# A change to a kernel

A Trainium2 kernel in Tile for eight cores. Each change is traced through the code before it is run; then its result is given, and at the end why.

## The inputs

From the reference program:

~~~python
kernel_name = 'mk_metaformer_d1_conv_nchw256_r2_8085ef'
_drawn_inputs = setup_float32
def setup_float32(seed: int=0):
    np.random.seed(seed)
    _w = jnp.asarray
    def _rec_inputs():
        import jax
        import jax.numpy as jnp
        _gk = jax.random.key(0)
        x = -0.0005153 + 1.001 * jax.random.normal(jax.random.fold_in(_gk, 1), (4, 128, 56, 56), jnp.float32)
        return x
    x = _rec_inputs()
    def _L0_conv_setup():
        import jax, jax.numpy as jnp
        import numpy as np
        B, C, G, K, S, P, R = (4, 128, 16, 7, 1, 3, 4)
        H = W = 56
        key = jax.random.key(0)
        k1, k2, k3 = jax.random.split(key, 3)
        x = jax.random.normal(k1, (B, C, H, W), jnp.float32)
        reduce_w = jax.random.normal(k2, (C // R, C), jnp.float32) * 0.05
        reduce_b = jnp.zeros((C // R,), jnp.float32)
        span_w = jax.random.normal(k3, (K * K * G, C // R), jnp.float32) * 0.05
        span_b = jnp.zeros((K * K * G,), jnp.float32)
        return {'x': x, 'reduce_w': reduce_w, 'reduce_b': reduce_b, 'span_w': span_w, 'span_b': span_b}
    _L0_conv_all = _L0_conv_setup()
    _L0_conv_in = {k: v for k, v in _L0_conv_all.items() if k in ('reduce_w', 'reduce_b', 'span_w', 'span_b')}
    del _L0_conv_all
    def _L0_ffn_setup():
        import jax, jax.numpy as jnp
        import numpy as np
        N_EXPERTS = 8
        TOP_K = 2
        key = jax.random.key(0)
        ks = jax.random.split(key, 5)
        B, T, C, E, H = (8, 1024, 128, 8, 341)
        scale = 1.0 / np.sqrt(C)
        return {'x': jax.random.normal(ks[0], (B, T, C), dtype=jnp.float32), 'router_w': jax.random.normal(ks[1], (E, C), dtype=jnp.float32) * scale, 'w1': jax.random.normal(ks[2], (E, H, C), dtype=jnp.float32) * scale, 'w2': jax.random.normal(ks[3], (E, C, H), dtype=jnp.float32) * (1.0 / np.sqrt(H)), 'w3': jax.random.normal(ks[4], (E, H, C), dtype=jnp.float32) * scale}
    _L0_ffn_all = _L0_ffn_setup()
    _L0_ffn_in = {k: v for k, v in _L0_ffn_all.items() if k in ('router_w', 'w1', 'w2', 'w3')}
    del _L0_ffn_all
    return {'x': x, 'L0_conv_reduce_w': _L0_conv_in['reduce_w'], 'L0_conv_reduce_b': _L0_conv_in['reduce_b'], 'L0_conv_span_w': _L0_conv_in['span_w'], 'L0_conv_span_b': _L0_conv_in['span_b'], 'L0_ffn_router_w': _L0_ffn_in['router_w'], 'L0_ffn_w1': _L0_ffn_in['w1'], 'L0_ffn_w2': _L0_ffn_in['w2'], 'L0_ffn_w3': _L0_ffn_in['w3']}
def setup_float32(seed=0):
    import zlib
    import numpy as np
    out = dict(_drawn_inputs(seed))
    spreads = {'L0_conv_reduce_b': (0.0, 0.1), 'L0_conv_span_b': (0.0, 0.1)}
    factors = {}
    for name, (base, spread) in spreads.items():
        noise = np.random.default_rng([zlib.crc32(name.encode()), seed]).standard_normal(out[name].shape)
        drawn = base * np.exp(spread * noise) if base else spread * noise
        out[name] = jnp.asarray(drawn.astype(out[name].dtype))
    for name, factor in factors.items():
        out[name] = (out[name] * factor).astype(out[name].dtype)
    return out
def setup_inputs():
    return {k: jnp.asarray(v).astype(jnp.bfloat16) for k, v in setup_float32(0).items()}
~~~

## The kernel

This version passes the check below.

~~~python
from contextlib import ExitStack
import concourse.bass as bass
from concourse import mybir
from concourse.kernels.custom_comms.operand import get_peer_info
from concourse.libnrt import ArmIdentity
DT = mybir.dt
AF = mybir.ActivationFunctionType
ALU = mybir.AluOpType
AX = mybir.AxisListType
BF, F32, F16 = DT.bfloat16, DT.float32, DT.float16
C, W, NE, HH = 128, 56, 8, 341
HC = 114
TOK = 784
CAP = 288
NS = NE * CAP
GC = 768
YP = 786
GA = 5
NA, NB = GA * CAP, (NE - GA) * CAP
MAGIC = 12582912.0
NT, TP = 7, 112
def input_shard_spec():
    return {"x": (("core_a", "core_b"), None, None, None)}
def kernel(tc, ins, outs):
    nc = tc.nc
    x = ins["x"]
    rw, rb = ins["L0_conv_reduce_w"], ins["L0_conv_reduce_b"]
    sw, sbias = ins["L0_conv_span_w"], ins["L0_conv_span_b"]
    wr, w1, w2, w3 = (ins["L0_ffn_" + n] for n in ("router_w", "w1", "w2", "w3"))
    out = outs[0]
    EN = mybir.EngineType
    T = {"P": 0.0, "A": 0.0, "D": 0.0, "G": 0.0}
    ready, used, banks = {}, {}, []
    def cost(key, op, n, out, quad):
        if key == "P":
            return max(25.0, n / 1.8) / (4 if quad else 1)
        if key == "A":
            return n / 1.2 + 60
        if key == "D":
            return (n / 1.85 if out.dtype == F16 and n > 300 else n / 0.96) + 70
        if n == NT:
            return 1460
        return n * 1.39 + 90 if op == "indirect_copy" else n / 0.6 + 100
    def track(key, op, a, k):
        if op not in ("matmul", "transpose", "activation", "memset", "reciprocal", "scalar_tensor_tensor", "tensor_copy",
                      "tensor_reduce", "tensor_scalar", "tensor_tensor", "indirect_copy"):
            return
        o = k.get("out", a[0])
        i = [v for v in list(a) + list(k.values()) if isinstance(v, bass.AP) and v is not o]
        n = o.free_size() if key == "P" else max([o.free_size()] + [v.free_size() for v in i if key == "D"])
        t = max([T[key], used.get("slot " + o.name, 0.0)] + [ready.get(v.name, 0.0) for v in i])
        T[key] = t + cost(key, op, n, o, "tile_position" in k and o.partition_size() == 32)
        ready[o.name] = T[key] + 110
        for v in [o] + i:
            used[v.name] = max(used.get(v.name, 0.0), T[key])
    class Timed:
        def __init__(self, eng, key):
            self.eng, self.key = eng, key
        def __getattr__(self, op):
            f = getattr(self.eng, op)
            if not callable(f):
                return f
            def call(*a, **k):
                track(self.key, op, a, k)
                return f(*a, **k)
            return call
    class NC:
        vector, scalar, tensor, gpsimd = Timed(nc.vector, "D"), Timed(nc.scalar, "A"), Timed(nc.tensor, "P"), Timed(nc.gpsimd, "G")
        sync = nc.sync
    def evac(o, i, cols, eng=None):
        if eng is None:
            t = ready.get(i.name, 0.0)
            eng = "A" if max(T["A"], t) + cols / 1.2 + 60 <= max(T["D"], t) + cols / 0.96 + 70 else "D"
        if eng == "A":
            NC.scalar.activation(o, i, AF.Copy)
        else:
            NC.vector.tensor_copy(o, i)
    def when(d):
        d = d() if callable(d) else d
        return 1e9 if d is None else d if isinstance(d, float) else ready.get(d[:].name, 0.0)
    def sched(*streams):
        live = list(streams)
        while live:
            best = None
            for g, bonus in live:
                key, deps = want.get(id(g)) or ("P", ())
                now = max(T["P"], T["A"], T["D"])
                if key == "P":
                    now = max(T["P"], now - 600)
                t = max(0.0, max([when(d) for d in deps] or [0.0]) - now - bonus)
                if best is None or t < best[0]:
                    best = t, g, bonus
            g = best[1]
            v = next(g, "end")
            if v == "end":
                live.remove(best[1:])
            else:
                want[id(g)] = (v[0], v[1:]) if v else None
    want = {}
    def merge(a, b, na=1, nb=1):
        live = [a, b]
        while live[0] is not None or live[1] is not None:
            for i, n in ((0, na), (1, nb)):
                for _ in range(n):
                    if live[i] is not None and next(live[i], "end") == "end":
                        live[i] = None
    def limit(g, n):
        for _ in range(n):
            yield next(g)
    def chain(*gens):
        for g in gens:
            yield from g
    def merge_gen(a, b):
        live = [a, b]
        while live:
            for g in list(live):
                if next(g, "end") == "end":
                    live.remove(g)
            yield
    def run(g):
        for _ in g:
            pass
    with ExitStack() as es:
        cst = es.enter_context(tc.tile_pool(name="cst", bufs=1))
        wk = es.enter_context(tc.tile_pool(name="wk", bufs=2))
        psp = es.enter_context(tc.tile_pool(name="psp", bufs=8, space=bass.MemoryType.PSUM))
        def pst(shape, dtype=F32, name="ps"):
            t = psp.tile(shape, dtype, name=name, tag="ps")
            banks.append(t[:].name)
            if len(banks) > 8:
                used["slot " + banks[-1]] = used.get(banks[-9], 0.0) + 110
            return t
        order = lambda: tc.manual_schedule(engines={EN.PE, EN.Activation, EN.DVE, EN.Pool, EN.SP})
        xb = cst.tile([128, 34, W], BF, name="xb")
        idn = cst.tile([128, 128], BF, name="idn")
        eps6 = cst.tile([128, 1], F32, name="eps6")
        cen = cst.tile([128, 128], BF, name="cen")
        onesm = cst.tile([128, 128], BF, name="onesm")
        rwn = cst.tile([32, 128], BF, name="rwn")
        spn = cst.tile([98, 8, 33], BF, name="spn")
        sbn = cst.tile([8, 98], BF, name="sbn")
        hrow = cst.tile([1, 33], BF, name="hrow")
        rwT = cst.tile([128, 128], BF, name="rwT")
        wrn = cst.tile([8, 128], BF, name="wrn")
        w1n = cst.tile([HC, NE, 3, 128], BF, name="w1n", tag="s0")
        w3n = cst.tile([HC, NE, 3, 128], BF, name="w3n", tag="s1")
        w2n = cst.tile([128, NE, HH], BF, name="w2n", tag="s2")
        xn = cst.tile([128, 34, W], BF, name="xn")
        xw = cst.tile([128, 6, 34, 16], BF, name="xw", tag="s4")
        spd = [cst.tile([128, 8, 160], BF, name=f"spd{o}") for o in range(2)]
        def startup():
            nc.scalar.preload_act_table_set("natural_log_exp_and_others")
            pid = nc.sync.partition_id()
            hb = pid & 1
            NC.vector.memset(xb[:, 0:3, :], 0.0)
            NC.vector.memset(xb[:, 31:34, :], 0.0)
            nc.sync.dma_start(out=xb[:, bass.ds(3 - hb * 3, 31), :], in_=x[0, :, bass.ds(hb * 25, 31), :])
            NC.gpsimd.memset(idn[:], 0.0)
            nc.gpsimd.affine_select(out=idn[:], in_=idn[:], pattern=[[-1, 128]], compare_op=ALU.not_equal, fill=1.0, base=0, channel_multiplier=1)
            NC.vector.memset(eps6[:], 1e-6)
            NC.vector.tensor_scalar(cen[:], idn[:], -1.0 / 128, None, op0=ALU.add)
            NC.vector.memset(onesm[:], 1.0 / 128)
            swv = sw[:, :].rearrange("(k p) r -> p k r", p=98)
            nc.scalar.dma_start(out=spn[:, :, 0:32], in_=swv)
            nc.scalar.dma_start(out=rwn[:], in_=rw[:, :])
            nc.scalar.dma_start(out=sbn[:], in_=sbias[:].rearrange("(k n) -> k n", k=8))
            nc.scalar.dma_start(out=hrow[:, 0:32], in_=rb[:].rearrange("(o n) -> o n", o=1))
            nc.scalar.dma_start(out=wrn[:], in_=wr[:, :])
            NC.vector.memset(hrow[:, 32:33], 1.0)
            NC.vector.memset(rwT[:], 0.0)
            for k in range(3):
                n = min(HC, HH - k * HC)
                nc.sync.dma_start(out=w1n[0:n, :, k, :], in_=w1[:, k * HC:k * HC + n, :].rearrange("e h c -> h e c"))
                nc.sync.dma_start(out=w3n[0:n, :, k, :], in_=w3[:, k * HC:k * HC + n, :].rearrange("e h c -> h e c"))
            nc.sync.dma_start(out=w2n[:], in_=w2[:, :, :].rearrange("e c h -> c e h"))
            NC.vector.memset(xw[:, 0, :, 0:3], 0.0)
            NC.vector.memset(xw[:, 5, :, 9:16], 0.0)
            for t in spd:
                NC.gpsimd.memset(t[:], 0.0)
        mhalf = cst.tile([TP, NT], F32, name="mhalf")
        NC.vector.memset(mhalf[:], -0.5)
        e4 = cst.tile([128, 4, 128], BF, name="e4")
        ce4 = cst.tile([128, 4, 128], BF, name="ce4")
        rs = cst.tile([128, 4], F32, name="rs")
        wrT = cst.tile([128, 8], BF, name="wrT")
        hbias = cst.tile([128, 1], F32, name="hbias")
        def table():
            nc.scalar.preload_act_table_set("silu_and_others")
            yield
        def masks():
            pt = pst([128, 8], BF)
            NC.tensor.transpose(pt[:], wrn[:], idn[0:8, 0:8])
            NC.vector.tensor_copy(wrT[:], pt[:])
            NC.vector.memset(e4[:], 0.0)
            yield
            for g in range(4):
                v = lambda t: t.rearrange("p (j g e) -> p g j e", g=4, e=8)[:, g]
                NC.vector.tensor_copy(v(e4[:, g, :]), v(idn[:]))
            yield
            NC.vector.tensor_reduce(rs[:], e4[:], axis=AX.X, op=ALU.add)
            NC.vector.tensor_scalar(rs[:], rs[:], 1.0 / 128, None, op0=ALU.mult)
            yield
            for g in range(4):
                NC.vector.tensor_scalar(ce4[:, g, :], e4[:, g, :], rs[:, g:g + 1], None, op0=ALU.subtract)
            yield
        K = {}
        def band(shape, dtype, pattern, fills, name, fill0=0.0):
            t = cst.tile(shape, dtype, name=name)
            NC.gpsimd.memset(t[:], fill0)
            for base, cm, op, fill in fills:
                nc.gpsimd.affine_select(out=t[:], in_=t[:], pattern=pattern, compare_op=op, fill=fill, base=base, channel_multiplier=cm)
            K[name] = t
        def routing_consts():
            for t in every:
                NC.gpsimd.memset(t[:], 0.0)
                yield
            band([TP, TP], BF, [[1, TP]], [(0, -1, ALU.is_gt, 0.0)], "ltri", 1.0)
            K["ones1"] = cst.tile([TP, TP], BF, name="ones1")
            NC.gpsimd.memset(K["ones1"][:], 1.0)
            yield
            K["eoff"] = cst.tile([1, NT, NE], BF, name="eoff")
            for e in range(NE):
                NC.gpsimd.memset(K["eoff"][:, :, e:e + 1], float(e * CAP - 1024))
            K["tie"] = cst.tile([TP, NE], F32, name="tie")
            for e in range(NE):
                NC.gpsimd.memset(K["tie"][:, e:e + 1], 1.0 + e * 2.0 ** -20)
            yield
            io = cst.tile([TP, 144, 2 * NT], DT.int32, name="io", tag="s3")
            nc.gpsimd.iota(io[:], pattern=[[1, 144], [0, 2 * NT]], base=0, channel_multiplier=0)
            yield
            K["ia"] = cst.tile([TP, 144, 2 * NT], F16, name="ia")
            NC.gpsimd.tensor_copy(K["ia"][:], io[:])
            yield
            K["ib"] = cst.tile([TP, 32, 2 * NT], F16, name="ib")
            NC.gpsimd.tensor_scalar(K["ib"][:], K["ia"][:, 0:32, :], -1024.0, None, op0=ALU.add)
            tki = cst.tile([TP, 2, NT], DT.int32, name="tki")
            nc.gpsimd.iota(tki[:], pattern=[[0, 2], [TP, NT]], base=0, channel_multiplier=1)
            K["tk"] = cst.tile([TP, 2 * NT], F16, name="tk")
            NC.gpsimd.tensor_copy(K["tk"][:], tki[:].rearrange("p a b -> p (a b)"))
            yield
            band([128, 8, 16], F16, [[0, 8], [-1, 16]], [(-32 * k, 1, ALU.not_equal, 1.0) for k in range(4)], "rep")
            yield
            band([TP, 8, 16], F16, [[0, 8], [-1, 16]], [(-16 * k, 1, ALU.not_equal, 1.0) for k in range(7)], "b16")
            yield
            band([TP, NT], F32, [[-16, NT]], [(0, 1, ALU.is_ge, 0.0)], "m7", 1.0)
            nc.gpsimd.affine_select(out=K["m7"][:], in_=K["m7"][:], pattern=[[16, NT]], compare_op=ALU.is_ge, fill=0.0, base=15, channel_multiplier=-1)
            yield
        def conv_weights():
            yield
            pt = pst([128, 32], BF)
            NC.tensor.transpose(pt[:], rwn[:], idn[0:32, 0:32])
            NC.vector.tensor_copy(rwT[:, 0:32], pt[:])
            NC.vector.memset(hbias[:], 0.0)
            ph = pst([33, 1])
            NC.tensor.matmul(ph[:], lhsT=hrow[:], rhs=idn[0:1, 0:1], start=True, stop=True)
            NC.vector.tensor_copy(hbias[0:33], ph[:])
            yield
            pt = pst([98, 8], BF)
            NC.tensor.transpose(pt[:], sbn[:], idn[0:8, 0:8])
            NC.vector.tensor_copy(spn[:, :, 32], pt[:])
            yield
            pt = pst([33, 8, 98], BF)
            for k in range(8):
                NC.tensor.transpose(pt[:, k, :], spn[:, k, :], idn[0:98, 0:98])
            for b, o in ((0, 0), (1, 49)):
                dst = spd[b][0:33, :, 32:144].rearrange("p k (y q) -> p k y q", q=16)[:, :, :, 0:7]
                for kk in range(8):
                    NC.vector.tensor_copy(dst[:, kk], pt[:, kk, o:o + 49].rearrange("p (y q) -> p y q", q=7))
                    if kk % 4 == 3:
                        yield
        def ln(r0, r1):
            n = (r1 - r0) * W
            xc = pst([128, 7 * W])
            NC.tensor.matmul(xc[:, 0:n], lhsT=cen[:], rhs=xb[:, r0:r1, :].rearrange("p a b -> p (a b)"), start=True, stop=True)
            sq = wk.tile([128, 7 * W], BF, name="sq")
            NC.scalar.activation(sq[:, 0:n], xc[:, 0:n], AF.Square)
            yield
            va = pst([128, 7 * W])
            NC.tensor.matmul(va[:, 0:n], lhsT=onesm[:], rhs=sq[:, 0:n], start=True, stop=True)
            lg = wk.tile([128, 7 * W], F32, name="ln")
            NC.scalar.activation(lg[:, 0:n], va[:, 0:n], AF.Ln, bias=eps6[:, 0:1])
            NC.scalar.activation(lg[:, 0:n], lg[:, 0:n], AF.Exp, scale=-0.5)
            yield
            xnf = xn[:, r0:r1, :].rearrange("p a b -> p (a b)")
            NC.vector.tensor_tensor(xnf, in0=xc[:, 0:n], in1=lg[:, 0:n], op=ALU.mult)
            NC.gpsimd.tensor_copy(xw[:, 0, r0:r1, 3:16], xn[:, r0:r1, 0:13])
            for tx in range(1, 5):
                (nc.vector if tx < 3 else nc.gpsimd).tensor_copy(xw[:, tx, r0:r1, :], xn[:, r0:r1, 10 * tx - 3:10 * tx + 13])
            NC.gpsimd.tensor_copy(xw[:, 5, r0:r1, 0:9], xn[:, r0:r1, 47:56])
            yield
        w1T = cst.tile([128, NE, 3, HC], BF, name="w1T")
        w3T = cst.tile([128, NE, 3, HC], BF, name="w3T")
        w2T = cst.tile([HC, NE, 3, 128], BF, name="w2T")
        def weight_prep():
            for e in range(NE):
                for wn, wT in ((w1n, w1T), (w3n, w3T)):
                    pt = pst([128, 3, HC], BF)
                    for k in range(3):
                        n = min(HC, HH - k * HC)
                        NC.tensor.transpose(pt[:, k, 0:n], wn[0:n, e, k, :], idn[0:n, 0:n])
                    evac(wT[:, e].rearrange("p a b -> p (a b)")[:, 0:HH], pt[:].rearrange("p a b -> p (a b)")[:, 0:HH], HH)
                    yield
                pt = pst([HC, 3, 128], BF)
                for k in range(3):
                    n = min(HC, HH - k * HC)
                    NC.tensor.transpose(pt[0:n, k, :], w2n[:, e, k * HC:k * HC + n], idn[:])
                evac(w2T[0:HC, e, 0:2, :], pt[0:HC, 0:2, :], 256)
                evac(w2T[0:HC - 1, e, 2, :], pt[0:HC - 1, 2, :], 128)
                yield
        hs = {}
        def reduce_h(hf):
            r0 = 14 * hf
            h = hs[hf] = wk.tile([128, 14, 60], BF, name="h")
            NC.gpsimd.memset(h[:, :, 56:60], 0.0)
            for k in range(2):
                ph = pst([128, 7 * W])
                NC.tensor.matmul(ph[:], lhsT=rwT[:], rhs=xn[:, r0 + 3 + 7 * k:r0 + 10 + 7 * k, :].rearrange("p a b -> p (a b)"), start=True, stop=True)
                NC.scalar.activation(h[:, 7 * k:7 * k + 7, 0:W], ph[:].rearrange("p (a b) -> p a b", b=W), AF.Identity, bias=hbias[:, 0:1])
                yield
        cv = {}
        def conv_b(hf):
            r0 = 14 * hf
            h = hs[hf]
            xt = wk.tile([128, 42, 128], BF, name="xt", tag="xt", bufs=1)
            B4 = [wk.tile([128, 4, 20, 42], BF, name="B", bufs=4) for _ in range(4)]
            cv[hf] = xt, B4
            def windows(i):
                t0, t1 = 8 * i, min(42, 8 * i + 8)
                pt = pst([128, 8, 128], BF)
                for t in range(t0, t1):
                    tx, ty = t // 7, t % 7
                    NC.tensor.transpose(pt[:, t - t0, :], xw[:, tx, r0 + 2 * ty:r0 + 2 * ty + 8, :].rearrange("p a b -> p (a b)"), idn[:])
                evac(xt[:, t0:t1, :], pt[:, 0:t1 - t0, :], (t1 - t0) * 128)
            for gp in range(8):
                for dy in range(2):
                    pb = [pst([128, 10, 42]) for _ in range(2)]
                    for dx in range(10):
                        for o in range(2):
                            st = 16 + (1 - dy) * 16 - dx
                            rhs = h[:, dy:14:2, dx:60:10].rearrange("p y t -> p t y")
                            NC.tensor.matmul(pb[o][:, dx, :], lhsT=spd[o][:, gp, st:st + 128], rhs=rhs, start=True, stop=True)
                    for o in range(2):
                        evac(B4[gp // 2][:, 2 * (gp % 2) + o, 10 * dy:10 * dy + 10, :], pb[o][:], 420)
                    yield
                if 1 <= gp < 7:
                    windows(gp - 1)
                    yield
        def conv_u(hf):
            xt, B4 = cv[hf]
            yield "P", B4[3]
            ur = wk.tile([128, 7, 8, W], BF, name="ur", bufs=1)
            cv[hf] = ur
            for ty in range(7):
                pu = pst([128, 8, 60])
                for tx in range(6):
                    t = tx * 7 + ty
                    nd = 10 if tx < 5 else 6
                    for j in range(4):
                        rhs = B4[j][:, :, :, t].rearrange("p g (y d) -> p (g y) d", y=2)[:, :, 0:nd]
                        NC.tensor.matmul(pu[32 * j:32 * j + 32, :, 10 * tx:10 * tx + nd], lhsT=xt[:, t, 32 * j:32 * j + 32], rhs=rhs, start=True, stop=True, tile_position=(0, 32 * j))
                evac(ur[:, ty], pu[:, :, 0:W], 448)
                yield
        def conv_e(hf, res):
            r0, ur = 14 * hf, cv[hf]
            yield "P", ur
            for msk, ident in ((ce4, cen), (e4, idn)):
                parts = []
                res.append(parts)
                for y0, y1 in ((0, 4), (4, 7)):
                    n = (y1 - y0) * 112
                    p = pst([128, 448])
                    for g in range(4):
                        NC.tensor.matmul(p[:, 0:n], lhsT=msk[:, g, :], rhs=ur[:, y0:y1, 2 * g:2 * g + 2, :].rearrange("p a b w -> p a (b w)"), start=(g == 0), stop=False)
                    NC.tensor.matmul(p[:, 0:n], lhsT=ident[:], rhs=xb[:, r0 + 3 + 2 * y0:r0 + 3 + 2 * y1, :].rearrange("p a b -> p (a b)"), start=False, stop=True)
                    parts.append((y0 * 112, n, p))
                    yield
        flat = lambda t: t.rearrange("p a b -> p (a b)")
        flat2 = lambda t: t.rearrange("p j a b -> p j (a b)")
        bc = lambda t: t.unsqueeze(2).to_broadcast([TP, NT, NE])
        def front(hf, res, F):
            part = lambda q, i: lambda: res[q][i][2] if len(res) > q and len(res[q]) > i else None
            ones1 = K["ones1"]
            yield "A", part(0, 0)
            sq = wk.tile([128, TOK], BF, name="sq2")
            hi = F["hi"] = wk.tile([128, TOK], BF, name="hi")
            lo = wk.tile([128, TOK], BF, name="lo")
            for i in range(2):
                o, n, p = res[0][i]
                evac(hi[:, o:o + n], p[:, 0:n], n)
                NC.scalar.activation(sq[:, o:o + n], p[:, 0:n], AF.Square)
                yield "D", hi
                NC.vector.tensor_tensor(lo[:, o:o + n], in0=p[:, 0:n], in1=hi[:, o:o + n], op=ALU.subtract)
                if i == 0:
                    yield "A", part(0, 1)
            yield "P", sq
            pv = pst([TP, NT])
            for k in range(NT):
                s = slice(k * TP, k * TP + TP)
                NC.tensor.matmul(pv[:, k:k + 1], lhsT=sq[:, s], rhs=onesm[:, 0:1], start=True, stop=True)
            yield "D", pv
            ve = wk.tile([TP, NT], F32, name="ve")
            NC.vector.tensor_scalar(ve[:], pv[:], 1e-5, None, op0=ALU.add)
            rstd = wk.tile([TP, NT], F32, name="rstd")
            NC.gpsimd.tensor_tensor(rstd[:], in0=ve[:], in1=mhalf[:], op=ALU.pow)
            rstb = F["rstb"] = wk.tile([TP, NT], BF, name="rstb")
            NC.gpsimd.tensor_copy(rstb[:], rstd[:])
            yield "P", lo
            pl = pst([TP, NT, NE])
            for k in range(NT):
                s = slice(k * TP, k * TP + TP)
                NC.tensor.matmul(pl[:, k, :], lhsT=hi[:, s], rhs=wrT[:], start=True, stop=False)
                NC.tensor.matmul(pl[:, k, :], lhsT=lo[:, s], rhs=wrT[:], start=False, stop=True)
            yield "D", pl
            m1 = wk.tile([TP, NT], F32, name="m1")
            NC.vector.tensor_reduce(m1[:], pl[:], axis=AX.X, op=ALU.max)
            yield "D", m1
            d = wk.tile([TP, NT, NE], F32, name="d")
            NC.vector.tensor_tensor(d[:], in0=pl[:], in1=bc(m1[:]), op=ALU.subtract)
            yield "D", d, rstd
            NC.vector.tensor_tensor(d[:], in0=d[:], in1=bc(rstd[:]), op=ALU.mult)
            yield "D", d
            dp = wk.tile([TP, NT, NE], F32, name="dp")
            NC.vector.scalar_tensor_tensor(dp[:], in0=d[:], scalar=1.0, in1=K["tie"][:].unsqueeze(1).to_broadcast([TP, NT, NE]), op0=ALU.subtract, op1=ALU.mult)
            th = F["th"] = wk.tile([TP, NT, NE], F32, name="th")
            NC.scalar.activation(th[:], d[:], AF.Tanh, scale=0.5)
            yield "D", dp
            NC.vector.tensor_reduce(m1[:], dp[:], axis=AX.X, op=ALU.max)
            yield "D", m1
            k1 = F["k1"] = wk.tile([TP, 2, NT, NE], F32, name="k12")
            NC.vector.tensor_tensor(k1[:, 0], in0=dp[:], in1=bc(m1[:]), op=ALU.is_equal)
            yield "D", k1
            d2 = wk.tile([TP, NT, NE], F32, name="d2")
            NC.vector.scalar_tensor_tensor(d2[:], in0=k1[:, 0], scalar=-1e30, in1=dp[:], op0=ALU.mult, op1=ALU.add)
            yield "D", d2
            m2 = wk.tile([TP, NT], F32, name="m2")
            NC.vector.tensor_reduce(m2[:], d2[:], axis=AX.X, op=ALU.max)
            yield "D", m2
            sel = wk.tile([TP, NT, NE], BF, name="sel")
            NC.vector.tensor_tensor(sel[:], in0=dp[:], in1=bc(m2[:]), op=ALU.is_ge)
            F["sel"] = sel
            yield "P", sel
            pp = pst([TP, NT, NE])
            ppf, self_ = flat(pp[:]), flat(sel[:])
            NC.tensor.matmul(ppf, lhsT=K["ltri"][:], rhs=self_, start=True, stop=False)
            NC.tensor.matmul(ppf, lhsT=ones1[0:1, :], rhs=flat(K["eoff"][:]), start=False, stop=False)
            for k in range(1, NT):
                NC.tensor.matmul(ppf[:, k * NE:], lhsT=ones1[:], rhs=self_[:, 0:(NT - k) * NE], start=False, stop=(k == NT - 1))
            NC.vector.tensor_tensor(k1[:, 1], in0=sel[:], in1=k1[:, 0], op=ALU.subtract)
            F["k12"] = k1
            yield "D", pp, k1
            sp_ = wk.tile([TP, 2, NT, NE], F32, name="sp_")
            NC.vector.tensor_tensor(flat2(sp_[:]), in0=ppf.unsqueeze(1).to_broadcast([TP, 2, NT * NE]), in1=flat2(k1[:]), op=ALU.mult)
            yield "D", sp_
            s12 = wk.tile([TP, 2 * NT], F32, name="s12")
            NC.vector.tensor_reduce(s12[:], sp_[:].rearrange("p j a b -> p (j a) b"), axis=AX.X, op=ALU.add)
            F["s12"] = s12
            yield "D", s12
            sa = wk.tile([TP, 2 * NT], F32, name="sa")
            NC.vector.tensor_scalar(sa[:], s12[:], -7.5, 1.0 / 16, op0=ALU.add, op1=ALU.mult)
            yield "D", sa
            NC.vector.tensor_scalar(sa[:], sa[:], MAGIC, None, op0=ALU.add)
            yield "D", sa
            sa16 = wk.tile([TP, 2 * NT], F16, name="sa16")
            NC.vector.tensor_scalar(sa16[:], sa[:], MAGIC - 64.0, None, op0=ALU.subtract)
            yield "D", sa16
            sb16 = wk.tile([TP, 2 * NT], F16, name="sb16")
            NC.vector.scalar_tensor_tensor(sb16[:], in0=sa16[:], scalar=-16.0, in1=s12[:], op0=ALU.mult, op1=ALU.add)
            oa = wk.tile([TP, 144, 2 * NT], F16, name="oa", bufs=1)
            NC.vector.tensor_tensor(oa[:], in0=K["ia"][:], in1=sa16[:].unsqueeze(1).to_broadcast([TP, 144, 2 * NT]), op=ALU.is_equal)
            ob = wk.tile([TP, 32, 2 * NT], F16, name="ob")
            NC.vector.tensor_tensor(ob[:], in0=K["ib"][:], in1=sb16[:].unsqueeze(1).to_broadcast([TP, 32, 2 * NT]), op=ALU.is_equal)
            yield "D", ob
            NC.vector.tensor_tensor(ob[:], in0=ob[:], in1=K["tk"][:].unsqueeze(1).to_broadcast([TP, 32, 2 * NT]), op=ALU.mult)
            yield "P", ob
            pi = pst([128, 144])
            for j in range(2 * NT):
                c = j % 4
                NC.tensor.matmul(pi[32 * c:32 * c + 32, :], lhsT=ob[:, :, j], rhs=oa[:, :, j], start=(j < 4), stop=(j >= 2 * NT - 4), tile_position=(0, 32 * c))
            yield "D", pi
            ix16 = wk.tile([128, 144], F16, name="ix16")
            NC.vector.tensor_copy(ix16[:], pi[:])
            yield "P", ix16
            pr = pst([128, 144])
            NC.tensor.matmul(pr[:], lhsT=flat(K["rep"][:]), rhs=ix16[:], start=True, stop=True)
            yield "D", pr, lambda: F.get("tn")
            tn = F["tn"]
            gix = F["gix"] = wk.tile([128, 144], DT.uint16, name="gix")
            NC.vector.tensor_scalar(gix[:], pr[:], float(TOK - 1), None, op0=ALU.min)
            xg = cst.tile([128, NS], BF, name=f"xg{hf}", tag=f"s{hf}")
            for k in range(3):
                NC.gpsimd.indirect_copy(xg[:, k * GC:(k + 1) * GC], tn[:], gix[:, k * 48:k * 48 + 48], i_know_this_is_slow=True)
                if k == 0:
                    F["xg0"] = T["G"] + 110.0
            F["xg"] = xg
        def side(hf, res, F):
            part = lambda q, i: lambda: res[q][i][2] if len(res) > q and len(res[q]) > i else None
            two = lambda t: flat(t).unsqueeze(1).to_broadcast([TP, 2, NT * NE])
            get = lambda n: lambda: F.get(n)
            yield "A", part(1, 0)
            yix = wk.tile([128, 2, 2, 50], DT.uint16, name="yix")
            NC.gpsimd.memset(yix[:], 0)
            t_bf = F["t_bf"] = wk.tile([128, TOK], BF, name="t_bf")
            for i in range(2):
                o, n, p = res[1][i]
                evac(t_bf[:, o:o + n], p[:, 0:n], n)
                if i == 0:
                    yield "A", part(1, 1)
            yield "P", get("rstb")
            pb = [pst([128, 4, TP]) for _ in range(2)]
            for k in range(NT):
                NC.tensor.matmul(pb[k // 4][:, k % 4, :], lhsT=F["rstb"][:, k:k + 1].to_broadcast([TP, 128]), rhs=idn[0:TP, 0:TP], start=True, stop=True)
            yield "D", pb[0]
            hi = F["hi"]
            tn = wk.tile([128, TOK], BF, name="tn")
            NC.vector.tensor_tensor(tn[:, 0:448], in0=hi[:, 0:448], in1=flat(pb[0][:]), op=ALU.mult)
            yield "D", pb[1]
            NC.vector.tensor_tensor(tn[:, 448:784], in0=hi[:, 448:784], in1=flat(pb[1][:, 0:3, :]), op=ALU.mult)
            F["tn"] = tn
            yield "D", get("th")
            th = F["th"]
            den = wk.tile([TP, NT, NE], F32, name="den")
            NC.vector.tensor_scalar(den[:], th[:], -1.0, 1.0, op0=ALU.mult, op1=ALU.add)
            yield "D", den
            NC.vector.reciprocal(den[:], den[:])
            yield "D", den
            ex = wk.tile([TP, NT, NE], F32, name="ex")
            NC.vector.scalar_tensor_tensor(ex[:], in0=th[:], scalar=1.0, in1=den[:], op0=ALU.add, op1=ALU.mult)
            yield "P", get("sel")
            pc = pst([TP, NE])
            for k in range(NT):
                NC.tensor.matmul(pc[:], lhsT=K["ones1"][:], rhs=F["sel"][:, k, :], start=(k == 0), stop=(k == NT - 1))
            yield "D", ex
            z = wk.tile([TP, NT], F32, name="z")
            NC.vector.tensor_reduce(z[:], ex[:], axis=AX.X, op=ALU.add)
            yield "D", pc
            NC.vector.tensor_reduce(F["mxc"][:, hf:hf + 1], pc[:], axis=AX.X, op=ALU.max)
            yield "D", get("k12")
            ge = wk.tile([TP, 2, NT, NE], F32, name="ge")
            NC.vector.tensor_tensor(flat2(ge[:]), in0=two(ex[:]), in1=flat2(F["k12"][:]), op=ALU.mult)
            ok = wk.tile([TP, 2], F32, name="ok")
            NC.vector.tensor_scalar(ok[:, 0:1], F["mxc"][:, hf:hf + 1], float(CAP), None, op0=ALU.is_le)
            NC.vector.tensor_scalar(ok[:, 1:2], F["mxc"][:, hf:hf + 1], float(CAP), None, op0=ALU.is_gt)
            yield "D", get("s12")
            r12 = wk.tile([TP, 2 * NT, NT], F16, name="r12")
            NC.vector.scalar_tensor_tensor(r12[:], in0=F["s12"][:].unsqueeze(2).to_broadcast([TP, 2 * NT, NT]), scalar=float(NS - 1 - 1024), in1=K["m7"][:].unsqueeze(1).to_broadcast([TP, 2 * NT, NT]), op0=ALU.min, op1=ALU.mult)
            yield "D", ge
            g12 = wk.tile([TP, 2, NT], F32, name="g12")
            NC.vector.tensor_reduce(g12[:], ge[:], axis=AX.X, op=ALU.add)
            yield "D", g12
            gs = wk.tile([TP, NT], F32, name="gs")
            NC.vector.tensor_tensor(gs[:], in0=g12[:, 0], in1=g12[:, 1], op=ALU.add)
            yield "D", gs
            NC.vector.scalar_tensor_tensor(gs[:], in0=z[:], scalar=1e-9, in1=gs[:], op0=ALU.mult, op1=ALU.add)
            yield "D", gs
            NC.vector.reciprocal(gs[:], gs[:])
            yield "P", r12, get("xg")
            pq = pst([128, 2, 49])
            NC.tensor.matmul(flat(pq[:]), lhsT=flat(K["b16"][:]), rhs=flat(r12[:]), start=True, stop=True)
            yield "D", gs
            gb = wk.tile([TP, 2, NT], BF, name="gb")
            NC.vector.scalar_tensor_tensor(gb[:], in0=g12[:], scalar=ok[:, 0:1], in1=gs[:].unsqueeze(1).to_broadcast([TP, 2, NT]), op0=ALU.mult, op1=ALU.mult)
            yield "D", pq
            NC.vector.tensor_scalar(yix[:, 0, :, 0:49], pq[:], 1024.0, float(NA), op0=ALU.add, op1=ALU.min)
            NC.vector.tensor_scalar(yix[:, 1, :, 0:49], pq[:], 1024.0 - NA + 1, 0.0, op0=ALU.add, op1=ALU.max)
            F["yix"] = yix
            F["ge"], F["gs"], F["ok"] = ge, gs, ok
            F["gb"] = gb
        def ffn(hf, F):
            yield "P", lambda: F.get("xg0")
            xg = F["xg"]
            ya_, yb_ = F["ya"] = cst.tile([128, NA + 1], BF, name=f"ya{hf}"), cst.tile([128, NB + 1], BF, name=f"yb{hf}")
            NC.vector.memset(ya_[:, NA:NA + 1], 0.0)
            NC.vector.memset(yb_[:, 0:1], 0.0)
            F["yg"] = {}
            F["gbc"] = gbc = cst.tile([128, 2, TOK], BF, name=f"gbc{hf}", tag=("s2", "s3")[hf])
            todo = []
            pys = {}
            def second(e, k, hh):
                m = min(HC, HH - k * HC)
                if k == 0:
                    pys[e] = pst([128, CAP])
                NC.tensor.matmul(pys[e][:], lhsT=w2T[0:m, e, k, :], rhs=hh[0:m], start=(k == 0), stop=(k == 2))
                if k == 2:
                    dst = ya_[:, e * CAP:e * CAP + CAP] if e < GA else yb_[:, 1 + (e - GA) * CAP:1 + (e - GA) * CAP + CAP]
                    evac(dst, pys.pop(e)[:], CAP)
                    if e in (GA - 1, NE - 1):
                        gather(e // GA if e < NE - 1 else 1)
            def gather(g):
                for j in range(2):
                    yg = cst.tile([128, YP], BF, name=f"yg{g}{j}")
                    NC.gpsimd.indirect_copy(yg[:], (ya_, yb_)[g][:], F["yix"][:, g, j, :], i_know_this_is_slow=True)
                    F["yg"][g, j] = yg
            for e in range(NE):
                se = slice(e * CAP, e * CAP + CAP)
                for k in range(3):
                    if e == 1 and k == 0:
                        yield "P", lambda: F.get("gb")
                    gb = F.get("gb")
                    m = min(HC, HH - k * HC)
                    p1 = pst([HC, CAP])
                    p3 = pst([HC, CAP])
                    NC.tensor.matmul(p1[0:m], lhsT=w1T[:, e, k, 0:m], rhs=xg[:, se], start=True, stop=True)
                    NC.tensor.matmul(p3[0:m], lhsT=w3T[:, e, k, 0:m], rhs=xg[:, se], start=True, stop=True)
                    sl = wk.tile([HC, CAP], BF, name="sl", bufs=3)
                    NC.scalar.activation(sl[0:m], p1[0:m], AF.Silu)
                    hh = wk.tile([HC, CAP], BF, name="hh", bufs=5)
                    NC.vector.tensor_tensor(hh[0:m], in0=sl[0:m], in1=p3[0:m], op=ALU.mult)
                    todo.append((e, k, hh))
                    if len(todo) > 3:
                        second(*todo.pop(0))
                    if e in (1, 2) and k < 2:
                        j, (k0, k1_) = e - 1, ((0, 4), (4, 7))[k]
                        p = pst([128, 4, TP])
                        for kk in range(k0, k1_):
                            NC.tensor.matmul(p[:, kk - k0, :], lhsT=gb[:, j, kk:kk + 1].to_broadcast([TP, 128]), rhs=idn[0:TP, 0:TP], start=True, stop=True)
                        n = (k1_ - k0) * TP
                        evac(gbc[:, j, k0 * TP:k1_ * TP], p[:, 0:k1_ - k0, :].rearrange("p a b -> p (a b)"), n)
                    yield
            while todo:
                second(*todo.pop(0))
                yield
        def combine(hf, F, o_sb, lag):
            po = [pst([128, 392]) for _ in range(2)]
            for i in range(2):
                NC.tensor.matmul(po[i][:], lhsT=idn[:], rhs=F["t_bf"][:, 392 * i:392 * i + 392], start=True, stop=False)
            for g, j in ((0, 0), (0, 1), (1, 0), (1, 1)):
                yg = F["yg"][g, j]
                ym = wk.tile([128, TOK], BF, name="ym")
                NC.vector.tensor_tensor(ym[:], in0=yg[:, 0:TOK], in1=F["gbc"][:, j, :], op=ALU.mult)
                for _ in range(lag):
                    yield
                for i in range(2):
                    NC.tensor.matmul(po[i][:], lhsT=idn[:], rhs=ym[:, 392 * i:392 * i + 392], start=False, stop=(g == 1 and j == 1))
            NC.scalar.activation(o_sb[:, 0:392], po[0][:], AF.Copy)
            NC.vector.tensor_copy(o_sb[:, 392:784], po[1][:])
        def ffn_dense():
            acc = cst.tile([128, 2, TOK], F32, name="acc", tag="s4")
            tmp = wk.tile([128, 3, 448], BF, name="tmp", tag="xt", bufs=1)
            tg, sl, hh = (tmp[:, i] for i in range(3))
            nc.vector.memset(acc[:], 0.0)
            for f in F:
                ge1 = wk.tile([TP, NT, NE], F32, name="ge1")
                nc.vector.tensor_tensor(ge1[:], in0=f["ge"][:, 0], in1=f["ge"][:, 1], op=ALU.add)
                nc.vector.tensor_tensor(ge1[:], in0=ge1[:], in1=bc(f["gs"][:]), op=ALU.mult)
                f["gt"] = wk.tile([TP, NT, NE], BF, name="gt")
                nc.vector.tensor_scalar(f["gt"][:], ge1[:], f["ok"][:, 1:2], None, op0=ALU.mult)
            pg, py = pst([128, 4, TP]), pst([128, 448])
            p1, p3 = pst([HC, 448]), pst([HC, 448])
            with tc.For_i(0, NE, 1) as e:
                we = bass.ds(e, 1)
                for hf in range(2):
                    tn, gt = F[hf]["tn"], F[hf]["gt"]
                    for k0, k1_ in ((0, 4), (4, 7)):
                        n = (k1_ - k0) * TP
                        s = slice(k0 * TP, k1_ * TP)
                        for k in range(k0, k1_):
                            nc.tensor.matmul(pg[:, k - k0, :], lhsT=gt[:, k, we].to_broadcast([TP, 128]), rhs=idn[0:TP, 0:TP], start=True, stop=True)
                        nc.vector.tensor_tensor(tg[:, 0:n], in0=tn[:, s], in1=pg[:].rearrange("p a b -> p (a b)")[:, 0:n], op=ALU.mult)
                        for k in range(3):
                            m = min(HC, HH - k * HC)
                            nc.tensor.matmul(p1[0:m, 0:n], lhsT=w1T[:, we, k, 0:m], rhs=tn[:, s], start=True, stop=True)
                            nc.tensor.matmul(p3[0:m, 0:n], lhsT=w3T[:, we, k, 0:m], rhs=tg[:, 0:n], start=True, stop=True)
                            nc.scalar.activation(sl[0:m, 0:n], p1[0:m, 0:n], AF.Silu)
                            nc.vector.tensor_tensor(hh[0:m, 0:n], in0=sl[0:m, 0:n], in1=p3[0:m, 0:n], op=ALU.mult)
                            nc.tensor.matmul(py[:, 0:n], lhsT=w2T[0:m, we, k, :], rhs=hh[0:m, 0:n], start=(k == 0), stop=(k == 2))
                        nc.vector.tensor_tensor(acc[:, hf, s], in0=acc[:, hf, s], in1=py[:, 0:n], op=ALU.add)
            for hf in range(2):
                t_bf = F[hf]["t_bf"]
                nc.vector.tensor_tensor(t_bf[:], in0=t_bf[:], in1=acc[:, hf], op=ALU.add)
        every = [cst.tile([128, 8, TOK], BF, name=f"every{i}") for i in range(2)]
        PA = {(a.node_id_4, a.logical): a.pa for a in (ArmIdentity(k, n=512) for k in range(512))}
        mine = [cst.tile([128, TOK], BF, name=f"mine{i}") for i in range(2)]
        mxc = cst.tile([TP, 2], DT.int32, name="mxc")
        F = [{"mxc": mxc}, {"mxc": mxc}]
        R = [[], []]
        def send(cc, hf):
            for arm in tc.SwitchCoreId([EN.Pool], n=512):
                rank = arm.logical % 8
                root = PA[arm.node_id_4, arm.logical - rank]
                if rank:
                    to = get_peer_info(arm.pa, root)
                    cc.remote_dma(every[hf][:, rank, :], mine[hf][:], remote_sem=cc.sems[4 * hf + rank // 2], pid=to.peer_pid, routing_id=to.peer_routing_id, dma_engine_mask=to.peer_dma_mask)
                else:
                    if hf == 0:
                        cc.wait_entry_barrier(synchronizes=[every[hf][:]])
                    for b in range(4):
                        inc = sum(bin(get_peer_info(PA[arm.node_id_4, arm.logical + r], root).peer_dma_mask).count("1") for r in range(max(1, 2 * b), 2 * b + 2))
                        cc.wait_inc(cc.sems[4 * hf + b], inc, acquire=[every[hf][:, max(1, 2 * b):2 * b + 2, :]])
            o_hf = lambda b, r: out[b].rearrange("c (h y) w -> c h (y w)", h=2)[:, r, hf * TOK:hf * TOK + TOK]
            nc.sync.dma_start(out=o_hf(0, 0), in_=mine[hf][:])
            nc.sync.dma_start(out=o_hf(0, 1), in_=every[hf][:, 1, :])
            for b in range(1, 4):
                eng = nc.scalar if b == 2 and hf == 1 else nc.sync
                eng.dma_start(
                    out=out[b].rearrange("c (h y) w -> c h (y w)", h=2)[:, :, hf * TOK:hf * TOK + TOK],
                    in_=every[hf][:, 2 * b:2 * b + 2, :],
                )
        with order():
            startup()
            merge(merge_gen(merge_gen(ln(0, 7), ln(7, 14)), ln(14, 20)), conv_weights())
            run(reduce_h(0))
            prep = merge_gen(weight_prep(), routing_consts())
            merge(conv_b(0), chain(ln(20, 27), ln(27, 34), reduce_h(1), table(), masks(), limit(prep, 9)), 1, 1)
            merge(conv_u(0), limit(prep, 7))
            b1 = conv_b(1)
            late = lambda f, *a: (yield from f(*a))
            y = chain(merge_gen(late(conv_e, 0, R[0]), merge_gen(limit(b1, 8), limit(prep, 4))), merge_gen(b1, prep), late(conv_u, 1), late(conv_e, 1, R[1]), late(front, 1, R[1], F[1]))
            sched((late(front, 0, R[0], F[0]), 250), (late(side, 0, R[0], F[0]), 150), (y, 200), (late(side, 1, R[1], F[1]), 100), (late(ffn, 0, F[0]), 0))
            mxa = cst.tile([TP, 1], DT.int32, name="mxa")
            NC.vector.tensor_reduce(mxa[:], mxc[:], axis=AX.X, op=ALU.max)
            g1 = ffn(1, F[1])
            for _ in range(6):
                next(g1)
        rv = nc.values_load(mxa[0:1, 0:1], min_val=0, max_val=2 * TOK)
        with tc.If(rv > CAP, preferred_fallthrough_block=False):
            ffn_dense()
        with tc.collective(replica_groups=[list(range(8))], shared_outs=[t[:] for t in every], sems=8) as cc:
            with order():
                for _ in combine(0, F[0], mine[0], 2):
                    next(g1)
            send(cc, 0)
            with order():
                run(g1)
                run(combine(1, F[1], mine[1], 0))
            send(cc, 1)
~~~

## The check

Each version is built for the chip and then run in the instruction-level simulator with its race detector on. The run must end, and the outputs must be finite and agree with the reference within bounds. A version can fail by a data race, a semaphore race, a deadlock, NaN or inf, wrong values, a read of memory that it has not written, or a refusal by the build. The simulator fills memory that was never written with NaN and refuses most reads of bytes that still belong to an earlier tile. Tile gives a tile its slot at its first write; tiles of one tag take their slots in the order in which the code first writes them, while other ready work may be reordered; a deadlock over slots is found when the kernel is built.

## Change 1, to the kernel above

~~~diff
--- before.py
+++ after.py
@@ -212,8 +212,8 @@
             K[name] = t
         def routing_consts():
             for t in every:
-                NC.gpsimd.memset(t[:], 0.0)
-                yield
+                for k in range(2):
+                    nc.sync.dma_start(out=t[:, 4 * k:4 * k + 4, :], in_=x[0].rearrange("c a b -> c (a b)").rearrange("c (k n) -> c k n", k=4))
             band([TP, TP], BF, [[1, TP]], [(0, -1, ALU.is_gt, 0.0)], "ltri", 1.0)
             K["ones1"] = cst.tile([TP, TP], BF, name="ones1")
             NC.gpsimd.memset(K["ones1"][:], 1.0)
~~~

### Trace

1. The only hunk is in `routing_consts`. For each of the two tiles in `every` ([128, 8, 784] BF, pool cst, own names, bufs 1), the Pool memset and the `yield` after it go. In their place come two `nc.sync.dma_start` calls from `x[0]` into planes 0:4 and 4:8. Touched are `every0`, `every1`, the SP queue, input `x`, the yield count, and the build-time clock `T["G"]`. No PSUM bank or shared tag is named.

2. Shapes. `x[0]` is [128, 56, 56], since startup reads `x[0, :, bass.ds(hb * 25, 31), :]` into 128 partitions. Flattened it is [128, 3136], and k=4 gives n=784, because 4*784 = 3136. The destination for k=0 is planes 0..3 and for k=1 planes 4..7, each [128, 4, 784]. Both sides are bf16, so there is no cast, which the Trainium skill's DMA page would reserve for GpSimd. Partitions come from dim 0 on the SBUF side. Each partition gets one 6272-byte stretch, so descriptors stay far below 65,535 per engine. All eight planes are written.

3. Does the lost pair of yields exhaust a generator? `limit` calls `next(g)`, which would raise if `prep` ended early. `prep` is `merge_gen(weight_prep(), routing_consts())` and yields once a round while either lives. `weight_prep` yields 3 per expert, 24 in all. `routing_consts` fell from 10 yields to 8. The limits take 9 + 7 + 4 = 20, under 24, and `merge_gen(b1, prep)` drains the rest. The longer generator sets the length, and it is untouched.

4. Do the constants move in a harmful way? Trip 1 now issues four DMAs, `ltri` and `ones1`; formerly trip 3 reached `ones1`. The constants now end two rounds sooner. `io` takes tag "s3"; its next user is `gbc1`, created in `ffn(1)` after the whole `sched`. No PSUM or `wk` tile is created there, so the rotation inside `conv_b(0)` does not shift through this.

5. Does the cost model alter issue order? Each memset charged 6272/0.6 + 100, about 10.55 us, to `T["G"]`; about 21 us disappear. `evac` compares only "A" and "D", with `ready` of its PSUM input, so G enters indirectly. `sched` sees G through `ready` of `rstd` and through `F["xg0"]`. A different interleaving of `front`, `side`, `y` and `ffn` is thus possible. Missing objects still give 1e9 from `when`, so a stream waiting on `F.get("tn")` or `F.get("gb")` yields to any ready one. By the time `front(0)` starts, both convolution halves of work have advanced P, A and D, so part of the 21 us is probably absorbed. PSUM order could still differ, and the exact order cannot be formed by hand; this leaves a small residual risk.

6. SP neighbours. Earlier on SP are the `xb`, `w1n`, `w3n` and `w2n` loads, which wait on no compute. The new transfers write tiles with no former owner and read an input that nothing writes. Nothing on SP can block them or be blocked in a cycle.

7. Who reads or overwrites `every` next? Locally, `send` issues `in_=every[hf][:, 1, :]` and `every[hf][:, 2 * b:2 * b + 2, :]`. Remotely, ranks 1..7 write `every[hf][:, rank, :]` on the root. Can an initial DMA land after a remote write? A later DMA on the same queue would not be ordered by issue, so a tracked completion is needed. `shared_outs=[t[:] for t in every]` declares both tiles at collective entry, and `synchronizes=[every[hf][:]]` names `every0`, only at hf 0. For `every1` the closure is the `shared_outs` declaration: Tile tracks a DMA write by its full semaphore as it does a Pool write. How the ready signal is built inside `tc.collective` is not printed. In time, the transfers begin during `conv_b(0)`, far ahead of the collective.

8. Values. On the root, planes 1..7 are replaced by remote data before the acquired reads, and plane 0 is never read, since `o_hf(0, 0)` takes `mine`. Non-root cores now write pieces of `x` instead of zeros. Their `out` was already not the answer, since `mine` goes to image 0 whatever the rank and the others were zeros; the check can rest only on the root. The data is finite and written.

9. Weighing: shapes, counts, queue and values close. The riskiest access is the asynchronous DMA write of `every1` against remote writes, closed by `shared_outs=[t[:] for t in every]`. A shifted `sched` order is second. Forecast: the version should pass.

Verdict before the run: it passes the check (chance of passing: 83 in 100).

### Result

The version passed the check.

## Why change 1 passed

A near version read memory that it had not written, or went out of bounds:

~~~text
concourse.bass_interp.WorkerFailure: Worker process crashed during simulation: 3 (exit code 1)
Worker 3 raised RuntimeError: Attempt to read data for sbuf tensor every0_131 (id: 33) accessed memory that's uninitialized
~~~

From that version to this one:

~~~diff
--- before.py
+++ after.py
@@ -212,4 +212,7 @@
             K[name] = t
         def routing_consts():
+            for t in every:
+                for k in range(2):
+                    nc.sync.dma_start(out=t[:, 4 * k:4 * k + 4, :], in_=x[0].rearrange("c a b -> c (a b)").rearrange("c (k n) -> c k n", k=4))
             band([TP, TP], BF, [[1, TP]], [(0, -1, ALU.is_gt, 0.0)], "ltri", 1.0)
             K["ones1"] = cst.tile([TP, TP], BF, name="ones1")
~~~

The place that could most easily break is the local read in `send`. On every core it issues `in_=every[hf][:, 1, :]` and `in_=every[hf][:, 2 * b:2 * b + 2, :]`, so it reads planes 1 to 7.

Only the root receives remote data there. Ranks 1 to 7 take `if rank:`, push `mine[hf]` into the root's tile, and get nothing into their own. Their planes are written only by what `routing_consts` puts there.

The near version lacks the loop of four `nc.sync.dma_start` calls. Worker 3 then stopped with "Attempt to read data for sbuf tensor every0_131", "uninitialized". The instruction is not named, but the only reads of `every[0]` in the printed code are the output DMAs in `send(cc, 0)`.

With the loop, planes 0:4 and 4:8 of both tiles are filled: 4 × 784 elements per partition per transfer, which is all 3136 of `x[0]`. In the kernel above, `NC.gpsimd.memset(t[:], 0.0)` did this. The rule, from the message and the code, is that every byte of an SBUF tile that a core's `dma_start` reads must have been written in that core's memory, by itself or by a peer, whatever its rank.

The fill must also land before peers write on the root. `shared_outs=[t[:] for t in every]` names both tiles at collective entry, and `synchronizes=[every[hf][:]]` names `every0`. The pass shows no race was reported; how entry waits is not printed.

On a chip. No chip run of this version is shown, and a pass in the simulator leaves that open.

The trace in hindsight. Step 8 decided it: non-root planes hold finite, written data, while remote data replaces the root's planes 1 to 7. Step 2's full coverage supports it.

Step 5 is false in "both convolution halves": when `front(0)` starts, only `conv_b(0)` and `conv_u(0)` are complete; `conv_b(1)` and `conv_u(1)` are still in `y`.

Step 6 is false in "which wait on no compute": the `xb` load can cover rows 31 to 33, which `NC.vector.memset(xb[:, 31:34, :], 0.0)` writes first, so it waits on Vector.

Step 7 is unsupported in "the transfers begin during `conv_b(0)`": that is their place in the code, but they wait on no compute of their own and follow only the startup loads on SP, so they can begin earlier.

Step 7 rested on the unprinted ready signal, and step 5 on an uncomputed schedule. The result settles both doubts for the simulator only.

To carry over. When the initial fill of a buffer shared between cores is replaced, check that the new write covers every plane that cores receiving no remote data still read, and that it is ordered before the peers' writes.
